# Two transformer blocks with linear and softmax attention and routed experts

A Trainium2 kernel in raw Bass, and a series of changes to it. Each change is traced through the code, then its result is given.

The kernel runs two blocks over 2048 tokens held as a `[128, 2048]` residual `xs`: convolutional linear attention followed by eight experts, then softmax attention followed by sixteen experts. Each engine has its own instruction stream, and named semaphores order every hand-over between them. PE writes projections, router logits, centred rows and expert products into eight PSUM banks, which the vector and scalar engines read out. The vector engine picks two experts per token and builds tables of tokens, items and destinations, from which GpSimd gathers rows by indirect DMA and PE loads its block and expert numbers. PSUM banks are reused many times, and where another engine reads the earlier contents, the reuse rests on a semaphore wait that shows they have been read.

## The inputs

The reference program's inputs, by name, type and shape:

~~~text
x: float32 [8, 128, 16, 16]
L0_conv_w_qkv: float32 [384, 128, 1, 1]
L0_conv_w_dw: float32 [384, 1, 5, 5]
L0_conv_w_pw: float32 [384, 8, 1, 1]
L0_conv_w_proj: float32 [128, 256, 1, 1]
L0_conv_bn_gamma: float32 [128]
L0_conv_bn_beta: float32 [128]
L0_conv_bn_mean: float32 [128]
L0_conv_bn_var: float32 [128]
L0_ffn_gate_w: float32 [8, 128]
L0_ffn_w1: float32 [8, 128, 512]
L0_ffn_b1: float32 [8, 512]
L0_ffn_w2: float32 [8, 512, 128]
L0_ffn_b2: float32 [8, 128]
L1_conv_wq: float32 [128, 128]
L1_conv_bq: float32 [128]
L1_conv_wk: float32 [128, 128]
L1_conv_bk: float32 [128]
L1_conv_wv: float32 [128, 128]
L1_conv_bv: float32 [128]
L1_conv_wo: float32 [128, 128]
L1_conv_bo: float32 [128]
L1_ffn_router_w: float32 [16, 128]
L1_ffn_gate_w: float32 [16, 128, 256]
L1_ffn_up_w: float32 [16, 128, 256]
L1_ffn_down_w: float32 [16, 256, 128]
~~~

## The kernel

This version passes the check below. Parts that the changes do not touch are left out, as marked.

~~~python
from contextlib import ExitStack
import concourse.bass as bass
from concourse import mybir
F32 = mybir.dt.float32
F16 = mybir.dt.float16
I32 = mybir.dt.int32
ALU = mybir.AluOpType
ACT = mybir.ActivationFunctionType
AX = mybir.AxisListType
C = 128
B, HW = 8, 16
S = HW * HW
T = B * S
CH = 512
NCH = T // CH
TT = T // 128
HD = 16
KS = 5
EDGE = KS // 2
G8 = 8
NG = 3 * C // G8
GT = C // G8
NH = C // HD
GU = 4
UPT = GT // GU
ORDER = (1, 2, 0)
UNITS = [(t, v) for t in ORDER for v in range(UPT)]
CWR = 3
STEPS = {12 + 5 * n // 2: (0, n) for n in range(B + 3)} | {4 * 2 * UPT + 6 + n: (1, n) for n in range(B + 1)}
MAPS_AHEAD = 4
LAST = len(UNITS) - 1
CONV_SENT = [16 * GU * len(UNITS) // 2 + (16 if i == LAST % 2 else 0) for i in range(2)]
E0, F0 = 8, 512
E1, F1 = 16, 256
M0 = F0 // 128
LN_C_EPS, LN_T_EPS, BN_EPS, DIV_EPS = 1e-6, 1e-5, 1e-5, 1e-15
W1_LOADS = 4
RING = 8
LOADS = 4
PE_FIRST = 6
UPS, HBUF, BEHIND = 4, 4, 4
EXPERT, BLOCK = 0, 1
NB = 2 * T // 128
def item_count(experts):
    return NB + experts - 1
NI0, NI1 = item_count(E0), item_count(E1)
def turned_by(n):
    return min(NB, 1 + 3 * n // 2, 4 + 9 * n // 8)
ATT_SCALE = float(C) ** -0.5
P_BANKS = (3, 6)
MASKED = -1e30
TAP = KS * HW + G8
TAP_PARTS = [(GT, GT + GU), (GT + GU, GT + 2 * GU), (GT + 2 * GU, 2 * GT), (2 * GT, 3 * GT), (0, GT)]
def metaformer(nc, x, x_tok, qkv_w, taps_in, late_w, w1, w2, b2, up1, down1, out):
    tok_dram = [nc.dram_tensor(f"tok{r}", (T, C), F32, kind="Internal").ap() for r in range(2)]
    y_dram = [nc.dram_tensor(f"y{r}", (2 * T, C), F32, kind="Internal").ap() for r in range(2)]
    ctx = ExitStack()
    with ctx:
        def sb(name, shape, dt=F32, own=ctx):
            return own.enter_context(nc.sbuf_tensor(name, shape, dt))
        def sem(name):
            return ctx.enter_context(nc.semaphore(name))
        bank = [ctx.enter_context(nc.psum_tensor(f"bank{i}", [128, CH], F32)) for i in range(8)]
        ident = sb("ident", [128, 128])
        center = sb("center", [128, 128])
        mean_w = sb("mean_w", [128, 1])
        ones = sb("ones", [128, 128])
        before = sb("before", [128, 128], F16)
        ones16 = sb("ones16", [128, 128], F16)
        place_id = sb("place_id", [128, 128, 2 * TT], F16)
        block_id = sb("block_id", [128, NB, 2 * TT], F16)
        low_high = sb("low_high", [128, 2, 2 * TT], I32)
        pair_id = sb("pair_id", [128, 2, TT], F16)
        tok_w = sb("tok_w", [128, 2, E1])
        end_cols = sb("end_cols", [128, 2, E1], F16)
        item_id = sb("item_id", [128, NI1])
        passed = sb("passed", [128, NI1, E1 - 1])
        blk16 = sb("blk16", [128, 128])
        rank = sb("rank", [128, E1])
        eps = sb("eps", [128, 3])
        act_scratch = sb("act_scratch", [128, 1])
        (W_Q, W_K, W_V, W_P0, W_P1, W_AQ, W_AK, W_AV, W_AO, W_SM) = range(10)
        wT = sb("wT", [128, 10, 128])
        wq_raw = sb("wq_raw", [128, 3, 128])
        SM = {n: i for i, n in enumerate(
            ["gamma", "beta", "mean", "var", "bq", "bk", "bv", "bo"])}
        ROUT0, ROUT1 = 8, 8 + E0
        B1ROW = ROUT1 + E1
        SMROWS = B1ROW + E0 * M0
        bn = sb("bn", [128, 4])
        bvo = sb("bvo", [128, 1])
        def vec(name):
            return wT[:, W_SM, SM[name]:SM[name] + 1]
        xs = sb("xs", [128, T])
        wide = sb("wide", [128, 2 * T])
        xn, xc = wide[:, 0:T], wide[:, T:2 * T]
        y_acc = wide
        ln_sq = sb("ln_sq", [128, T])
        ln_r = sb("ln_r", [128, 2, TT])
        tok_ss = sb("tok_ss", [128, TT])
        tok_std = sb("tok_std", [128, TT])
        x_stat = sb("x_stat", [128, TT, 6])
        x_mv = sb("x_mv", [128, TT, 2])
        tok_inv = sb("tok_inv", [128, TT])
        att = [xc, ln_sq]
        rt = [sb(f"rt{i}", [128, TT, E1]) for i in range(3)]
        hots = sb("hots", [128, 2, E1, TT])
        chosen = sb("chosen", [128, E1, TT], F16)
        tiles_in = sb("tiles_in", [128, 2, 128], F16)
        ends = sb("ends", [128, E1])
        item = sb("item", [128, 5, NI1])
        beyond = sb("beyond", [128, NI1, E1 - 1])
        col_id = sb("col_id", [128, 1])
        rv = sb("rv", [128, 8, TT])
        slot_i = sb("slot_i", [128, 2 * TT], I32)
        slot_parts = sb("slot_parts", [128, 2, 2 * TT], I32)
        place = sb("place", [128, 2, 2, TT], F16)
        pair_w = sb("pair_w", [128, 2, TT])
        dest = [sb(f"dest{r}", [128, NB], I32) for r in range(2)]
        token = [sb(f"token{r}", [128, NB], I32) for r in range(2)]
        items = [sb(f"items{r}", [1, 2, NI1 + 1], I32) for r in range(2)]
# ... lines 122 to 144 left out
        mid_ctx.close()
        w_up0 = sb("w_up0", [128, E0 * F0], F32, moe_ctx)
        w_down0 = sb("w_down0", [128, E0 * M0 * C], F32, moe_ctx)
        b2_all = sb("b2_all", [128, E0 * C], F32, moe_ctx)
        hot_ctx = ExitStack()
        place_hot = sb("place_hot", [128, 128, 2 * TT], F16, hot_ctx)
# ... lines 151 to 188 left out
        wov_mm, wov_out = sem("wov_mm"), sem("wov_out")
        tok_logits, tok_sqd = sem("tok_logits"), sem("tok_sqd")
        tok_root, tok_scale = sem("tok_root"), sem("tok_scale")
        rt_mask, rt_prefix, rt_place, rt_value = sem("rt_mask"), sem("rt_prefix"), sem("rt_place"), sem("rt_value")
        rt_weights, rt_totals, rt_tiles_in = sem("rt_weights"), sem("rt_totals"), sem("rt_tiles_in")
        acc_zero = sem("acc_zero")
        rt_inverse, rt_table = sem("rt_inverse"), sem("rt_table")
        rows_mm, rows_copied = sem("rows_mm"), sem("rows_copied")
        rows_out = [sem("rows_out0"), sem("rows_out1")]
# ... lines 198 to 221 left out
        def nd_bank(i):
            return 6 + i % 2 if i < B else (6, 7, 3)[(i - B) % 3]
# ... lines 224 to 235 left out
                engine.wait_ge(conv_mm, u - CWR + 1)
            engine.tensor_tensor(
                cw[:, u % CWR, i, :, :].rearrange("p k (o x) -> p k o x", x=HW),
                taps[:, g, KS * HW:TAP].unsqueeze(1).unsqueeze(3).broadcast_to([128, KS, G8, HW]),
                taps[:, g, 0:KS * HW].rearrange("p (k x) -> p k x", x=HW).unsqueeze(2)
                .broadcast_to([128, KS, G8, HW]),
                ALU.mult).then_inc(cw_built[i % 2], 1)
        IN_BOUNDS = "experts are counts of E - 1 comparisons, and a block is an item's number less its expert, kept in range"
        def item_values(which, r, what, NI, most, v, upto):
            while len(v) < min(upto, NI):
                n = len(v)
                v += engine_values(which, items[r][0:1, what, n:min(n + LOADS, NI)], most)
        def engine_values(which, table, most):
            return nc.values_load_multi_w_load_instructions(
                table, engines=(which,), min_val=0, max_val=most,
                skip_runtime_bounds_check_because=IN_BOUNDS)[1]
        HEAD_BANKS = ((0, 1, 2, 3), (7, 5, 4, 6), (2, 3, 7, 5))
        ROW_BANKS = ((6, 7, 2, 3), (3, 6, 4, 5))
        LOGIT_BANKS = ((0, 1), (7, 2))
        SLOT_BANKS = ((4, 5), (0, 1))
        Q_LEAD = 4
        def row_tile(r, i):
            return bank[ROW_BANKS[r][i // 4]][:, (i % 4) * 128:(i % 4 + 1) * 128]
        def chunk(t, c, n=CH):
            return t[:, c * n:(c + 1) * n]
        def y_load(queue, r, k):
            queue.wait_ge(moe[r].scattered, 16 * NB)
            for c in range(NCH):
                queue.dma_start(chunk((xc, ln_sq)[k], c).rearrange("p (t c) -> p t c", c=C),
                                y_dram[r][k * T + c * CH:k * T + (c + 1) * CH, :]
                                .rearrange("(t p) c -> p t c", p=128)).then_inc(y_in[c], 16)
        @block.sync
        def _(sp):
            def x_load(c):
                sp.dma_start(chunk(xs, c), chunk(x, c)).then_inc(x_in, 16)
            def xt_load(c):
                sp.dma_start(chunk(xc, c), chunk(x_tok, c)).then_inc(xt_in[c], 16)
# ... lines 273 to 307 left out
            sp.wait_ge(x1_ready, NCH)
            sp.dma_start(b2_all[:, :], b2.rearrange("(a e) f -> a (e f)", a=1).broadcast_to([128, E0 * C]))\
                .then_inc(moe_w[0], 16)
            rows_store(0)
# ... lines 312 to 319 left out
            for c in range(NCH):
                sp.wait_ge(x_moe, NCH + c + 1)
                sp.dma_start(chunk(out, c), chunk(xs, c)).then_inc(stored, 16)
            sp.wait_ge(stored, 16 * NCH)
        @block.gpsimd
        def _(pool):
# ... lines 326 to 383 left out
            def moe_pool(r, E):
# ... lines 385 to 387 left out
                pool.wait_ge(rows_out[r], 16 * NCH)
                pool.wait_ge(rt_table, 4 * r + 1)
                for j in range(NB):
                    if j >= RING:
                        pool.wait_ge(m.turned, j - RING + 1)
                    pool.indirect_dma_start(
                        out=x_rows[:, j % RING, :], out_offset=None, in_=tok_dram[r],
                        in_offset=bass.IndirectOffsetOnAxis(ap=token[r][:, j:j + 1], axis=0))\
                        .then_inc(gathered[j % RING], 16)
                pool.wait_ge(rt_table, 4 * r + 4)
                for s in range(NB):
                    pool.wait_ge(m.y, s + E)
# ... lines 400 to 403 left out
            def join(c):
                pool.wait_ge(y_weighed, 4 * c + 4)
                pool.wait_ge(y_added, 4 * c + 4)
                pool.tensor_tensor(chunk(xs, c), chunk(xc, c), chunk(ln_sq, c), ALU.add).then_inc(x_moe, 1)
            def normalise(c):
                inv = ln_r[:, 1, 4 * c:4 * c + 4]
                pool.wait_ge(ln_inv, c + 1)
                pool.tensor_tensor(chunk(xc, c).rearrange("p (t c) -> p t c", c=C),
                                   chunk(xs, c).rearrange("p (t c) -> p t c", c=C),
                                   inv.unsqueeze(2).broadcast_to([128, 4, C]), ALU.mult).then_inc(ln_norm, 1)
            moe_pool(0, E0)
            for c in range(NCH + 1):
                if c < NCH:
# ... lines 417 to 421 left out
        def _(act):
            act.dma_start(wq_raw[:, :, :], qkv_w).then_inc(qkv_in, 16)
            def load_table(func):
                act.activation(act_scratch[:, :], eps[:, 0:1], func)
            def ln_root_of(c):
                act.wait_ge(ln_aggr, 4 * c + 4)
                act.activation(ln_r[:, 0, 4 * c:4 * c + 4], x_mv[:, 4 * c:4 * c + 4, 1], ACT.Sqrt, bias=eps[:, 0:1])\
                    .then_inc(ln_root, 1)
# ... lines 430 to 504 left out
            def token_scales(r):
                E = (E0, E1)[r]
# ... lines 507 to 521 left out
            def router_exp(r):
                act.wait_ge(rt_diff, r + 1)
                act.activation(rv[:, 3, :], rv[:, 2, :], ACT.Exp).then_inc(rt_exp, 1)
            def token_rows(r):
                for i in range(TT):
                    if i == 0:
                        act.wait_ge(tok_scale, r + 1)
                    act.activation(ln_sq[:, i * 128:(i + 1) * 128], row_tile(r, i), ACT.Copy,
                                   scale=tok_inv[:, i:i + 1]).then_inc(rows_copied, 1)
            def moe_act(r, E, NI):
                m = moe[r]
                if r == 0:
                    act.wait_ge(moe_w[0], 48)
                    act.wait_ge(rt_table, 2)
                else:
                    act.wait_ge(moe_w[1], 16 * 2 * W1_LOADS)
                    act.wait_ge(rt_table, 6)
                load_table((ACT.Gelu_apprx_tanh, ACT.Silu)[r])
                es = []
# ... lines 541 to 565 left out
            def weigh_first(r, c):
                for i in range(4 * c, 4 * c + 4):
                    if i % 4 == 0:
                        act.wait_ge(y_in[c], 32 * (r + 1))
                    act.activation(xc[:, i * 128:(i + 1) * 128], xc[:, i * 128:(i + 1) * 128], ACT.Copy,
                                   scale=pair_w[:, 0, i:i + 1]).then_inc(y_weighed, 1)
            def norm_columns(c):
                act.wait_ge(ln_turned, c + 1)
                act.activation(chunk(xn, c), bank[4 + c % 2][:, :], ACT.Copy).then_inc(ln_out, 1)
            def query_key_copy(c):
                for j, (dst, b) in enumerate(((sq_q, "bq"), (sq_k, "bk"))):
                    act.wait_ge(sq_qk_mm, 2 * c + j + 1)
                    act.activation(chunk(dst, c), bank[6 + j][:, :], ACT.Identity, bias=vec(b)).then_inc(sq_qk_out, 1)
            token_scales(0)
            token_rows(0)
            router_exp(0)
            moe_act(0, E0, NI0)
            load_table(ACT.Sqrt)
            y_load(act, 0, 1)
            act.wait_ge(rt_weights, 1)
            weigh_first(0, 0)
            weigh_first(0, 1)
            ln_root_of(0)
            weigh_first(0, 2)
            weigh_first(0, 3)
            norm_columns(0)
            ln_root_of(1)
            query_key_copy(0)
            ln_root_of(2)
            norm_columns(1)
            query_key_copy(1)
            ln_root_of(3)
            load_table(ACT.Exp)
            for c in (2, 3):
                norm_columns(c)
                query_key_copy(c)
            for i in range(B + 2):
                if i < B:
                    st = sq_st[:, i % 3, :, :]
                    act.wait_ge(sq_max, i + 1)
                    act.activation(st[:, 1, :], st[:, 0, :], ACT.Copy, scale=-ATT_SCALE).then_inc(sq_nmax, 1)
                    act.wait_ge(sq_nmax, i + 1)
                    if i >= 3:
                        act.wait_ge(sq_norm, 2 * (i - 2))
                    for j in range(2):
                        act.activation(sq_p[:, i % 3, j, :], bank[i % 3][:, j * S:(j + 1) * S], ACT.Exp,
                                       bias=st[:, 1, j:j + 1], scale=ATT_SCALE,
                                       accum_out=st[:, 2, j:j + 1]).then_inc(sq_exp, 1)
                if i >= 2:
# ... lines 615 to 621 left out
            token_scales(1)
            token_rows(1)
            router_exp(1)
            moe_act(1, E1, NI1)
# ... lines 626 to 630 left out
        def _(dve):
# ... lines 632 to 660 left out
            def divide(h, b):
                i = h * B + b
                nd = bank[nd_bank(i)][:, 0:2 * (128 + NH)].rearrange("p (j n) -> p j n", j=2)
                d0, d1 = den[:, i % 2, 0, :, :], den[:, i % 2, 1, :, :]
                dve.wait_ge(nd_mm, i + 1)
                dve.tensor_scalar(d0, nd[:, :, 128:128 + NH], DIV_EPS, None, ALU.add).then_inc(den_step, 1)
                dve.wait_ge(den_step, 2 * i + 1)
                dve.reciprocal(d1, d0).then_inc(den_step, 1)
                dve.wait_ge(den_step, 2 * i + 2)
                if i >= 2:
                    dve.wait_ge(att_turned, i - 1)
                dve.tensor_tensor(att_rows[:, i % 2, :, :].rearrange("p j (h d) -> p j h d", d=HD),
                                  nd[:, :, 0:128].rearrange("p j (h d) -> p j h d", d=HD),
                                  d1.unsqueeze(3).broadcast_to([128, 2, NH, HD]), ALU.mult)\
                    .then_inc(att_div, 1)
# ... lines 676 to 679 left out
            for s in range(GU * len(UNITS)):
# ... lines 681 to 685 left out
                if s == 11:
                    dve.wait_ge(w_in, 16)
                    dve.wait_ge(router_mm, 1)
                    dve.tensor_copy(tok_w[:, 0, 0:E0], bank[7][:, 0:E0])
                    dve.tensor_copy(tok_w[:, 1, 0:E1], bank[7][:, E0:E0 + E1])
                    dve.tensor_copy(wT[:, W_AQ:W_AK + 1, :],
                                    bank[7][:, 128:384].rearrange("p (j q) -> p j q", j=2))
# ... lines 693 to 714 left out
            dve.wait_ge(x_in, 16 * NCH)
            dve.tensor_scalar(xs[:, :], xs[:, :], bn[:, 3:4], None, ALU.add).then_inc(bn_step, 1)
            n_rt = [0]
            def step(ins):
                n_rt[0] += 1
                ins.then_inc(rt_chain, 1)
                dve.wait_ge(rt_chain, n_rt[0])
            def token_inverse(r):
                dve.wait_ge(tok_root, 2 * r + 2)
                dve.reciprocal(tok_inv[:, :], tok_std[:, :]).then_inc(tok_scale, 1)
            def choice_views(r, E, a, b):
                l2, eq, sc = (t[:, a:b, 0:E] for t in rt)
                oh1, oh2 = (hots[:, k, 0:E, a:b].rearrange("p e t -> p t e") for k in range(2))
                m1, d, mx = (rv[:, k, a:b] for k in (0, 2, 4))
                rk = rank[:, 0:E].unsqueeze(1).broadcast_to([128, b - a, E])
                def per_e(v):
                    return v.unsqueeze(2).broadcast_to([128, b - a, E])
                return l2, eq, sc, oh1, oh2, m1, d, mx, rk, per_e
            def first_choice(r, E, a, b):
                l2, eq, sc, oh1, oh2, m1, d, mx, rk, per_e = choice_views(r, E, a, b)
                lg = bank[LOGIT_BANKS[r][2 * a // TT]][:, a * E:b * E].rearrange("p (t e) -> p t e", e=E)
                dve.wait_ge(tok_logits, (b // 8, 2 + b // 2)[r])
                step(dve.tensor_reduce(m1, lg, AX.X, ALU.max))
                step(dve.tensor_tensor(eq, lg, per_e(m1), ALU.subtract))
                if r == 0:
                    dve.wait_ge(tables, 15 + E1)
                step(dve.scalar_tensor_tensor(out=sc, in0=eq, scalar=0.0, in1=rk, op0=ALU.is_ge, op1=ALU.mult))
                step(dve.tensor_reduce(mx, sc, AX.X, ALU.max))
                step(dve.tensor_tensor(oh1, sc, per_e(mx), ALU.is_equal))
            def second_choice(r, E, a, b):
                l2, eq, sc, oh1, oh2, m1, d, mx, rk, per_e = choice_views(r, E, a, b)
                step(dve.scalar_tensor_tensor(out=l2, in0=oh1, scalar=MASKED, in1=eq, op0=ALU.mult, op1=ALU.add))
                step(dve.tensor_reduce(d, l2, AX.X, ALU.max))
                step(dve.tensor_tensor(l2, l2, per_e(d), ALU.subtract))
                step(dve.scalar_tensor_tensor(out=sc, in0=l2, scalar=0.0, in1=rk, op0=ALU.is_ge, op1=ALU.mult))
                step(dve.tensor_reduce(mx, sc, AX.X, ALU.max))
                step(dve.tensor_tensor(oh2, sc, per_e(mx), ALU.is_equal))
                dve.tensor_tensor(chosen[:, 0:E, a:b], hots[:, 0, 0:E, a:b], hots[:, 1, 0:E, a:b], ALU.add)\
                    .then_inc(rt_mask, 1)
            def router(r, E):
                first_choice(r, E, TT // 2, TT)
                second_choice(r, E, TT // 2, TT)
                d = rv[:, 2, :]
# ... lines 758 to 785 left out
                NI = item_count(E)
# ... lines 787 to 791 left out
                step(dve.tensor_copy(place_of[:, :], totals[:, 0:NB]))
                dve.tensor_scalar(token[r][:, :], place_of[:, :], T - 1, None, ALU.bitwise_and).then_inc(rt_table, 1)
                step(dve.tensor_reduce(e_f, gone, AX.X, ALU.add))
                dve.tensor_copy(items[r][:, EXPERT, 0:NI], item[0:1, 0, 0:NI]).then_inc(rt_table, 1)
                step(dve.tensor_tensor(b_f, item_id[:, 0:NI], e_f, ALU.subtract))
                step(dve.tensor_scalar(item[0:1, 2, 0:NI], item[0:1, 1, 0:NI], float(NB - 1), 128.0, ALU.min, ALU.mult))
                dve.tensor_tensor(items[r][:, BLOCK, 0:NI], item[0:1, 2, 0:NI], item[0:1, 0, 0:NI], ALU.add)\
                    .then_inc(rt_table, 1)
                dve.tensor_scalar(dest[r][:, :], place_of[:, :], 2 * T - 1, None, ALU.bitwise_and).then_inc(rt_table, 1)
            def item_masks(r, E):
                NI = item_count(E)
# ... lines 803 to 815 left out
            def moe_vector(r, E, NI, w_up):
                m = moe[r]
                UP = (F0, 2 * F1)[r]
                dve.wait_ge(moe_w[r], 16 * (3, 2 * W1_LOADS)[r])
                dve.wait_ge(rt_table, 4 * (r + 1))
                place = []
                dve.wait_ge(acc_zero, r + 1)
# ... lines 823 to 861 left out
            def moe_sum(r, c):
                dve.wait_ge(y_in[c], 32 * (r + 1))
                dve.wait_ge(y_turned, NCH * r + c + 1)
                for i in range(4 * c, 4 * c + 4):
                    rows = slice(i * 128, (i + 1) * 128)
                    dve.scalar_tensor_tensor(out=ln_sq[:, rows], in0=ln_sq[:, rows], scalar=pair_w[:, 1, i:i + 1],
                                             in1=bank[c][:, (i % 4) * 128:(i % 4 + 1) * 128],
                                             op0=ALU.mult, op1=ALU.add).then_inc(y_added, 1)
            def join_last(c):
                dve.wait_ge(y_weighed, TT + 4 * c + 4)
                dve.wait_ge(y_added, TT + 4 * c + 4)
                dve.tensor_tensor(chunk(xs, c), chunk(xc, c), chunk(ln_sq, c), ALU.add).then_inc(x_moe, 1)
            def ln_stats_of(c):
                dve.wait_ge(x_moe, c + 1)
                for i in range(4 * c, 4 * c + 4):
                    dve.bn_stats(x_stat[:, i, :], xs[:, i * 128:(i + 1) * 128]).then_inc(ln_stats, 1)
                for i in range(4 * c, 4 * c + 4):
                    dve.wait_ge(ln_stats, i + 1)
                    dve.bn_aggr(x_mv[:, i, :], x_stat[:, i, :]).then_inc(ln_aggr, 1)
            def ln_inverse(c):
                dve.wait_ge(ln_root, c + 1)
                dve.reciprocal(ln_r[:, 1, 4 * c:4 * c + 4], ln_r[:, 0, 4 * c:4 * c + 4]).then_inc(ln_inv, 1)
            def value_rows(c):
                dve.wait_ge(sq_v_mm, c + 1)
                dve.tensor_copy(sq_vT[:, 4 * c:4 * c + 4, :],
                                bank[c][:, :].rearrange("p (j q) -> p j q", j=4)).then_inc(sq_v_out, 1)
            for n in range(B + 6):
                if n >= 7 and n % 2 == 1:
                    c = (n - 7) // 2
                    dve.wait_ge(proj_mm, c + 1)
                    if c == 0:
                        dve.wait_ge(bn_step, 6)
                    dve.scalar_tensor_tensor(out=chunk(xs, c), in0=bank[c][:, :], scalar=bn[:, 2:3],
                                             in1=chunk(xs, c), op0=ALU.mult, op1=ALU.add).then_inc(x1_ready, 1)
                    if c == 2:
                        first_choice(0, E0, 0, TT // 2)
                    if c == 3:
                        second_choice(0, E0, 0, TT // 2)
                if n < B:
                    divide(1, n)
            router(0, E0)
            moe_vector(0, E0, NI0, w_up0)
            dve.wait_ge(rt_weights, 1)
            for c in range(NCH + 2):
                if c < NCH:
                    moe_sum(0, c)
                if 1 <= c <= NCH:
                    ln_stats_of(c - 1)
                if c >= 3:
                    value_rows(c - 3)
                if 1 <= c <= NCH:
                    ln_inverse(c - 1)
            for i in range(B + 3):
                if i < B:
                    dve.wait_ge(sq_s, i + 1)
                    dve.tensor_reduce(sq_st[:, i % 3, 0, :], bank[i % 3][:, :].rearrange("p (j m) -> p j m", j=2),
                                      AX.X, ALU.max).then_inc(sq_max, 1)
                if i == 0:
                    value_rows(3)
                if 1 <= i <= B:
                    k = i - 1
                    st = sq_st[:, k % 3, :, :]
                    dve.wait_ge(sq_exp, 2 * k + 2)
                    dve.reciprocal(st[:, 3, :], st[:, 2, :]).then_inc(sq_inv, 1)
                    dve.wait_ge(sq_inv, k + 1)
                    if k >= 2:
                        dve.wait_ge(sq_turned, k - 1)
                    for j in range(2):
                        dve.tensor_scalar(sq_pn[:, k % 2, j, :], sq_p[:, k % 3, j, :],
                                          st[:, 3, j:j + 1], None, ALU.mult).then_inc(sq_norm, 1)
                if 3 <= i < B + 3:
                    k = i - 3
                    image = xs[:, k * S:(k + 1) * S]
                    dve.wait_ge(sq_mm, k + 1)
                    dve.tensor_scalar(image, bank[4 + k % 2][:, 0:S], bvo[:, :], None, ALU.add).then_inc(x3_ready, 1)
                if i == B - 1:
                    first_choice(1, E1, 0, TT // 2)
                if i == B:
                    second_choice(1, E1, 0, TT // 2)
# ... lines 941 to 949 left out
        def _(pe):
            pe.wait_ge(norm_consts, 9)
            def keep_clock(b, n):
                for _ in range(n):
                    pe.matmul(bank[b][:, :], ident[:, :], ones[:, :].unsqueeze(1).broadcast_to([128, 4, 128]),
                              start=True, stop=True)
# ... lines 956 to 1009 left out
            def num_den(h, b):
                i = h * B + b
                pe.wait_ge(kv_masked, i + 1)
                if i == 1:
                    pe.wait_ge(wov_out, 1)
                if h == 1:
                    pe.wait_ge(q_copied, b + 1)
                if i == B + 2:
                    pe.wait_ge(kv_copied, 2 * B)
                elif i >= 2:
                    pe.wait_ge(att_div, i - 1 if i < B + 2 else i - 2)
                n = 128 + NH
                for j in range(2):
                    mm = pe.matmul(bank[nd_bank(i)][:, j * n:(j + 1) * n],
                                   q_rows[:, b, 8 * j:8 * j + 8, :], kvm[:, b, :],
                                   start=True, stop=True)
                mm.then_inc(nd_mm, 1)
            def turn_rows(h, b):
                i = h * B + b
                pe.wait_ge(att_div, i + 1)
                pe.wait_ge(kv_masked, min(i + 2, (h + 1) * B))
                if i >= 2:
                    pe.wait_ge(att_out, i - 1)
                for j in range(2):
                    mm = pe.transpose(bank[4 + (i + 1) % 2][:, S + j * 128:S + (j + 1) * 128],
                                      att_rows[:, i % 2, j, :], ident[:, :])
                mm.then_inc(att_turned, 1)
            stages = (turn_kv, kv_product, num_den, turn_rows)
            for s in range(GU * len(UNITS)):
                if 2 <= s < 2 + NCH:
                    head(2, s - 2)
                if s == 10:
                    pe.wait_ge(w_in, 16)
                    pe.wait_ge(head_a, 3 * NCH)
                    pe.matmul(bank[7][:, 0:E0 + E1], center[:, :], wT[:, W_SM, ROUT0:ROUT0 + E0 + E1],
                              start=True, stop=True)
                    pe.matmul(bank[7][:, 128:384], center[:, :], wT[:, W_AQ:W_AK + 1, :].rearrange("p j q -> p (j q)"),
# ... lines 1047 to 1076 left out
                    mm = pe.matmul(bank[b][:, i * 128 + y0 * B:i * 128 + y1 * B], cw[:, u % CWR, i, k, :],
                                   cmap[:, t, v * GU + i, (y0 + k - EDGE) * B:(y1 + k - EDGE) * B],
                                   start=(k == EDGE), stop=(k == 4))
                if i == GU - 1 or u == LAST:
                    mm.then_inc(conv_mm, 1)
            pe.wait_ge(att_out, B)
            pe.wait_ge(kv_copied, 2 * B)
            for c in (2, 1, 0):
                if c < 2:
                    pe.wait_ge(conv_copied, LAST + GU - c)
                pe.matmul(bank[c][:, :], wT[:, W_P0, :], chunk(att[0], c), start=True, stop=False)
            for i in range(2):
                pe.wait_ge(conv_sent[i], CONV_SENT[i])
            def token_logits(r, a, b):
                E = (E0, E1)[r]
                pe.wait_ge((x1_ready, x3_ready)[r], b // (4, 2)[r])
                for i in range(a, b):
                    mm = pe.matmul(bank[LOGIT_BANKS[r][2 * i // TT]][:, i * E:(i + 1) * E], xs[:, i * 128:(i + 1) * 128],
                                   tok_w[:, r, 0:E], start=True, stop=True)
                mm.then_inc(tok_logits, 1)
            def token_rows(r, g):
                for i in range(4 * g, 4 * g + 4):
                    mm = pe.matmul(row_tile(r, i), xs[:, i * 128:(i + 1) * 128], center[:, :], start=True, stop=True)
                mm.then_inc(rows_mm, 1)
            pe.wait_ge(router_out, 1)
            for n in range(B + 4):
                if n < B:
                    num_den(1, n)
                if 2 <= n < B + 2:
                    turn_rows(1, n - 2)
                if n == B + 2:
                    token_logits(0, 0, 8)
                    token_rows(0, 0)
                if n >= 5 and n % 2 == 1:
                    c = (n - 5) // 2
                    if c == 3:
                        pe.wait_ge(att_div, 2 * B - 2)
                        pe.matmul(bank[c][:, :], wT[:, W_P0, :], chunk(att[0], c), start=True, stop=False)
                    pe.wait_ge(att_out, B + 2 * c + 2)
                    pe.matmul(bank[c][:, :], wT[:, W_P1, :], chunk(att[1], c), start=False, stop=True)\
                        .then_inc(proj_mm, 1)
            def slots(r, E):
                totals, slot = (bank[b] for b in SLOT_BANKS[r])
                if r == 0:
                    token_rows(0, 1)
                    token_logits(0, 8, 16)
                else:
                    token_logits(1, 14, 16)
                    token_rows(1, 0)
                    token_rows(1, 1)
                token_rows(r, 2)
                token_rows(r, 3)
                keep_clock(SLOT_BANKS[r][1], 2)
                nh = TT * E // 128
                pe.wait_ge(rt_mask, 2 * r + 2)
                for h in range(nh):
                    mm = pe.matmul(totals[:, h * 128:(h + 1) * 128],
                                   chosen[:, 8 * h:8 * h + 8, :].rearrange("p e t -> p (e t)"), ones16[:, :],
                                   start=True, stop=True)
                mm.then_inc(rt_totals, 1)
                pe.matmul(slot[:, 0:TT * E], before[:, :], chosen[:, 0:E, :].rearrange("p e t -> p (e t)"),
                          start=True, stop=False)
                pe.wait_ge(rt_tiles_in, r + 1)
                for g in range(nh):
                    for h in range(g + 1):
                        pe.matmul(slot[:, g * 128:(g + 1) * 128], tiles_in[:, h, :],
                                  (before if g == h else ones16)[:, :], start=False, stop=(h == nh - 1))
                for h in range(nh):
                    mm = pe.matmul(slot[:, 256:256 + E], tiles_in[:, h, :], end_cols[:, h, 0:E],
                                   start=(h == 0), stop=(h == nh - 1))
                mm.then_inc(rt_prefix, 1)
                pe.wait_ge(rt_value, r + 1)
                for i in range(2 * TT):
                    if i % TT == 0:
                        pe.wait_ge(rt_place, 2 * r + i // TT + 1)
                    mm = pe.matmul(totals[:, 0:NB], place_hot[:, :, i], block_val[:, 0:NB, i],
                                   start=(i == 0), stop=(i == 2 * TT - 1))
                mm.then_inc(rt_inverse, 1)
                pe.wait_ge(rows_copied, TT * (r + 1))
                keep_clock(2, 2)
            def moe_tensor(r, E, NI, w_down):
                m = moe[r]
                K = (M0, 2)[r]
                UP = (F0, 2 * F1)[r]
                pe.wait_ge(rt_table, 4 * r + 3)
                pe.wait_ge(moe_w[r], 16 * (3, 2 * W1_LOADS)[r])
                pe.wait_ge(rows_copied, TT * (r + 1))
                place = []
                for n in range(NI + BEHIND):
                    item_values(mybir.EngineType.PE, r, BLOCK, NI, (NB - 1) * C + E - 1, place,
                                LOADS * (n + PE_FIRST))
                    if 0 <= n - 1 < NI:
                        j = n - 1
                        pe.wait_ge(m.w, j + 1)
                        pe.wait_ge(m.x_copied, min(j + 1, NB))
                        if j >= UPS:
                            pe.wait_ge(m.h_in, j - UPS + 1)
                        for i in range(UP // 128):
                            mm = pe.matmul(bank[2 + j % UPS][:, i * 128:(i + 1) * 128],
                                           w_block[:, j % 3, i * 128:(i + 1) * 128],
                                           x_cols[:, bass.ds(place[j] & ((NB - 1) * C), 128)],
                                           start=True, stop=True)
                        mm.then_inc(m.up, 1)
                    for k in range(turned_by(n - 1) if n else 0, turned_by(n)):
                        pe.wait_ge(gathered[k % RING], 16 * ((r * NB + k) // RING) + 16)
                        if k >= 2:
                            pe.wait_ge(m.x_copied, k - 1)
                        pe.transpose(bank[k % 2][:, 0:128], x_rows[:, k % RING, :], ident[:, :]).then_inc(m.turned, 1)
                    if n >= BEHIND:
                        j = n - BEHIND
                        ej = place[j] & (E - 1)
                        pe.wait_ge((m.act, m.h_in)[r], j + 1)
                        if j >= 2:
                            pe.wait_ge(m.y, j - 1)
                        for i in range(K):
                            mm = pe.matmul(bank[6 + j % 2][:, 0:C], h_cols[:, j % HBUF, i * 128:(i + 1) * 128],
                                           w_down[:, bass.ds(ej * (K * C) + i * C, C)],
                                           start=(i == 0), stop=(i == K - 1))
                        mm.then_inc(m.down, 1)
            def turn_residual():
                for i in range(TT):
                    mm = pe.transpose(bank[i // 4][:, (i % 4) * 128:(i % 4 + 1) * 128],
                                      xs[:, i * 128:(i + 1) * 128], ident[:, :])
                    if i % 4 == 3:
                        mm.then_inc(y_turned, 1)
            slots(0, E0)
            moe_tensor(0, E0, NI0, w_down0)
            turn_residual()
            keep_clock(4, 4)
            def queries_keys(c):
                pe.wait_ge(ln_out, c + 1)
                for j in range(2):
                    if c >= 1:
                        pe.wait_ge(sq_qk_out, 2 * (c - 1) + j + 1)
                    pe.matmul(bank[6 + j][:, :], wT[:, W_AQ + j, :], chunk(xn, c),
                              start=True, stop=True).then_inc(sq_qk_mm, 1)
            def values(c):
                for i in range(4 * c, 4 * c + 4):
                    mm = pe.matmul(bank[c][:, (i % 4) * 128:(i % 4 + 1) * 128], xn[:, i * 128:(i + 1) * 128],
                                   wT[:, W_AV, :], start=True, stop=True)
                mm.then_inc(sq_v_mm, 1)
            def scores(b):
                pe.wait_ge(sq_qk_out, 2 * (b // 2) + 2)
                if b < 3:
                    pe.wait_ge(sq_v_out, b + 1)
                if b >= 3:
# ... lines 1223 to 1228 left out
            def turn_p(b):
                pe.wait_ge(sq_norm, 2 * (b + 1))
                if b == 0:
                    pe.wait_ge(sq_v_out, 4)
                if b >= 2:
                    pe.wait_ge(sq_copied, b - 1)
                for j in range(2):
                    for m in range(2):
                        mm = pe.transpose(bank[P_BANKS[b % 2]][:, m * S + j * 128:m * S + (j + 1) * 128],
                                          sq_pn[:, b % 2, j, m * 128:(m + 1) * 128], ident[:, :])
                mm.then_inc(sq_turned, 1)
            def weigh_v(b):
                if b >= 2:
                    pe.wait_ge(x3_ready, b - 1)
                for j in range(2):
                    pe.matmul(bank[4 + b % 2][:, j * 128:(j + 1) * 128],
                              xs[:, b * S + j * 128:b * S + (j + 1) * 128], ident[:, :], start=(j == 0), stop=False)
                pe.wait_ge(sq_copied, b + 1)
                for m in range(2):
                    mm = pe.matmul(bank[4 + b % 2][:, 0:S], sq_vT[:, 2 * b + m, :], sq_pT[:, b % 2, m, :],
                                   start=False, stop=(m == 1))
                mm.then_inc(sq_mm, 1)
            turn_norm(0)
            queries_keys(0)
            for c in range(1, NCH):
                turn_norm(c)
                values(c - 1)
                queries_keys(c)
            scores(0)
            values(3)
            for i in range(B + 3):
                if 1 <= i < B:
                    scores(i)
                if 2 <= i < B + 2:
                    turn_p(i - 2)
                if 3 <= i < B + 3:
                    weigh_v(i - 3)
                if i >= 4:
                    token_logits(1, 2 * i - 8, 2 * i - 6)
            slots(1, E1)
            moe_tensor(1, E1, NI1, w_down1)
            turn_residual()
_INS = ['x', 'L0_conv_w_qkv', 'L0_conv_w_dw', 'L0_conv_w_pw', 'L0_conv_w_proj', 'L0_conv_bn_gamma',
        'L0_conv_bn_beta', 'L0_conv_bn_mean', 'L0_conv_bn_var', 'L0_ffn_gate_w', 'L0_ffn_w1', 'L0_ffn_b1',
        'L0_ffn_w2', 'L0_ffn_b2', 'L1_conv_wq', 'L1_conv_bq', 'L1_conv_wk', 'L1_conv_bk', 'L1_conv_wv',
        'L1_conv_bv', 'L1_conv_wo', 'L1_conv_bo', 'L1_ffn_router_w', 'L1_ffn_gate_w', 'L1_ffn_up_w',
        'L1_ffn_down_w']
def _laid_out(np, x, w_qkv, w_dw, w_pw, w_proj, bn_gamma, bn_beta, bn_mean, bn_var, gate_w, w1, b1, w2, b2,
              wq, bq, wk, bk, wv, bv, wo, bo, router_w, gate_ws, up_ws, down_ws):
    x_c = x.transpose(1, 0, 2, 3).reshape(C, T)
    x_tok = x.transpose(0, 2, 3, 1).reshape(TT, 128, C).transpose(1, 0, 2).reshape(128, T)
    qkv = w_qkv.reshape(NH, 3, HD, C).transpose(3, 1, 0, 2).reshape(C, 3, 128)
    dw = w_dw.reshape(NG, G8, KS, KS)
    pw = w_pw.reshape(NG, G8, G8)
    order = [(g // 2) * 6 + 2 * t + g % 2 for t in range(3) for g in range(GT)]
    taps = np.zeros((G8, HW, NG, TAP), np.float32)
# ... lines 1285 to 1291 left out
    rows = [v.reshape(1, C) for v in (bn_gamma, bn_beta, bn_mean, bn_var, bq, bk, bv, bo)]
    small = np.concatenate(rows + [gate_w, router_w, b1.reshape(E0 * M0, 128)])
    late[:, 6, 0:small.shape[0]] = small.T
    return {
        "x_c": x_c, "x_tok": x_tok, "qkv": qkv, "taps": taps.reshape(128, NG, TAP), "late": late,
        "w1": w1.transpose(1, 0, 2).reshape(C, E0 * F0),
        "w2": w2.reshape(E0, M0, 128, C).transpose(2, 0, 1, 3).reshape(128, E0 * M0 * C),
        "b2": b2,
        "up1": np.stack([gate_ws, up_ws], axis=1).transpose(2, 0, 1, 3).reshape(C, E1 * 2 * F1),
        "down1": down_ws.reshape(E1, 2, 128, C).transpose(2, 0, 1, 3).reshape(128, E1 * 2 * C),
    }
def kernel(**inputs):
# ... lines 1304 to 1309 left out
    for name, a in _laid_out(_np, *(_np.asarray(inputs[n]) for n in _INS)).items():
        a = _np.ascontiguousarray(a)
        arrays[f"in_{name}_dram"] = a
        args.append(nc.dram_tensor(f"in_{name}_dram", a.shape, _mybir.dt.from_np(a.dtype), kind="ExternalInput").ap())
    args.append(nc.dram_tensor("out_dram", (C, T), F32, kind="ExternalOutput").ap())
# ... lines 1315 to 1319 left out
~~~

## The check

Each version is built for the chip and then run in the instruction-level simulator with its race detector on. The run must end, and the outputs must be finite and agree with the reference within bounds. A version can fail by a data race (a PSUM bank conflict among them), a semaphore race, a deadlock, NaN or inf, wrong values, a read of memory that it has not written, or a refusal by the build. The simulator fills memory that was never written with NaN and refuses most reads of bytes that still belong to an earlier tile.

## Change 1, to the kernel above

~~~diff
--- before.py
+++ after.py
@@ -893,9 +893,9 @@
                         dve.wait_ge(bn_step, 6)
                     dve.scalar_tensor_tensor(out=chunk(xs, c), in0=bank[c][:, :], scalar=bn[:, 2:3],
                                              in1=chunk(xs, c), op0=ALU.mult, op1=ALU.add).then_inc(x1_ready, 1)
+                    if c == 1:
+                        first_choice(0, E0, 0, TT // 2)
                     if c == 2:
-                        first_choice(0, E0, 0, TT // 2)
-                    if c == 3:
                         second_choice(0, E0, 0, TT // 2)
                 if n < B:
                     divide(1, n)
~~~

The vector engine now calls `first_choice` for the first half of the first router's tokens after residual chunk 1, and `second_choice` after chunk 2, each one chunk earlier. Two things are to be checked: whether the `tok_logits` count that `first_choice` awaits can arrive from `x1_ready` at 2 alone, and whether `bank[0]` has been read as projection output before `token_logits(0, 0, 8)` overwrites it.

PE calls `token_logits(0, 0, 8)` at n = 10, behind `pe.wait_ge((x1_ready, x3_ready)[r], b // (4, 2)[r])`, which is 2. The residuals of chunks 0 and 1 run at vector n = 7 and 9, both ahead of the moved call. The second awaits `proj_mm` at 2, so PE has ended its n = 7, since matmuls complete in program order (the Trainium skill, "TensorE: Matmul & The Clock Gate"). For n = 8 and 9 PE awaits `att_div` at 16, from `divide(1, 7)` at vector n = 7; `kv_masked` at 16, already met in `num_den(1, 7)`; and `att_out` at 14, for rows transposed by n = 7. `first_choice` awaits 8 // 8 = 1, which this call gives on its last tile.

Tiles 0 to 7 fill columns 0 to 63 of `bank[0]`. Its projection output is read by the chunk 0 residual, whose increment is the first of the two in `x1_ready`. Until `rt_mask` reaches 2, PE then writes banks 6, 3, 7, 1, 2 and 5 only. The logits stay undisturbed while they are read.

Verdict: it passes the check.

Result: the version passed the check.

## Change 2, on top of change 1

~~~diff
--- before.py
+++ after.py
@@ -250,8 +250,8 @@
                 table, engines=(which,), min_val=0, max_val=most,
                 skip_runtime_bounds_check_because=IN_BOUNDS)[1]
         HEAD_BANKS = ((0, 1, 2, 3), (7, 5, 4, 6), (2, 3, 7, 5))
-        ROW_BANKS = ((6, 7, 2, 3), (3, 6, 4, 5))
-        LOGIT_BANKS = ((0, 1), (7, 2))
+        ROW_BANKS = ((0, 1, 2, 3), (2, 3, 6, 4))
+        LOGIT_BANKS = (4, 7)
         SLOT_BANKS = ((4, 5), (0, 1))
         Q_LEAD = 4
         def row_tile(r, i):
@@ -732,8 +732,8 @@
                 return l2, eq, sc, oh1, oh2, m1, d, mx, rk, per_e
             def first_choice(r, E, a, b):
                 l2, eq, sc, oh1, oh2, m1, d, mx, rk, per_e = choice_views(r, E, a, b)
-                lg = bank[LOGIT_BANKS[r][2 * a // TT]][:, a * E:b * E].rearrange("p (t e) -> p t e", e=E)
-                dve.wait_ge(tok_logits, (b // 8, 2 + b // 2)[r])
+                lg = bank[LOGIT_BANKS[r]][:, a * E:b * E].rearrange("p (t e) -> p t e", e=E)
+                dve.wait_ge(tok_logits, (b // 4, NCH + b // 2)[r])
                 step(dve.tensor_reduce(m1, lg, AX.X, ALU.max))
                 step(dve.tensor_tensor(eq, lg, per_e(m1), ALU.subtract))
                 if r == 0:
@@ -1091,7 +1091,7 @@
                 E = (E0, E1)[r]
                 pe.wait_ge((x1_ready, x3_ready)[r], b // (4, 2)[r])
                 for i in range(a, b):
-                    mm = pe.matmul(bank[LOGIT_BANKS[r][2 * i // TT]][:, i * E:(i + 1) * E], xs[:, i * 128:(i + 1) * 128],
+                    mm = pe.matmul(bank[LOGIT_BANKS[r]][:, i * E:(i + 1) * E], xs[:, i * 128:(i + 1) * 128],
                                    tok_w[:, r, 0:E], start=True, stop=True)
                 mm.then_inc(tok_logits, 1)
             def token_rows(r, g):
@@ -1104,8 +1104,10 @@
                     num_den(1, n)
                 if 2 <= n < B + 2:
                     turn_rows(1, n - 2)
+                if n == B + 1:
+                    token_logits(0, 0, 4)
                 if n == B + 2:
-                    token_logits(0, 0, 8)
+                    token_logits(0, 4, 8)
                     token_rows(0, 0)
                 if n >= 5 and n % 2 == 1:
                     c = (n - 5) // 2
@@ -1118,8 +1120,9 @@
             def slots(r, E):
                 totals, slot = (bank[b] for b in SLOT_BANKS[r])
                 if r == 0:
+                    token_logits(0, 8, 12)
                     token_rows(0, 1)
-                    token_logits(0, 8, 16)
+                    token_logits(0, 12, 16)
                 else:
                     token_logits(1, 14, 16)
                     token_rows(1, 0)
~~~

Each router's logits move to one bank, the row banks are reassigned, and the first router's logits are issued and counted in four groups of four tiles. Two things are to be checked: whether `bank[4]` is free of earlier contents still needed when `token_logits(0, 0, 4)` writes it, and whether each `tok_logits` threshold in `first_choice` equals the increments issued through its last tile.

`turn_rows(1, 7)` has i = 15 and transposes into `bank[4 + (i + 1) % 2]`, which is `bank[4]`, columns 256 to 511. PE issues it at n = 9, and `token_logits(0, 0, 4)` follows at once into columns 0 to 31 of that bank. The transposed rows must still be copied out by another engine, as PE cannot read PSUM. `att_out` counts those copies: `turn_rows` awaits i - 1 = 14, which reaches i = 13, and 16 is first awaited at n = 11, for c = 3.

Ahead of the logits stands only `x1_ready` at 4 // 4 = 1. That increment precedes `divide(1, 7)` on the vector engine, whose `att_div` `turn_rows(1, 7)` awaited, so it is already there. The logit write and the copy's read of `bank[4]` are unordered. Disjoint columns do not help: the Trainium skill's "PSUM — Partial Sum Buffer" makes any shared bank and quadrant a collision.

The thresholds do hold. Four calls give 1 to 4 against b // 4 = 2 and 4, and pairs of tiles then give 8 and 12.

Verdict: it fails with a data race.

Result: the version failed with a data race.

~~~text
PsumBankConflict: PSUM bank conflict (core 0): Activation READ(bank4) and the earlier PE WRITE(bank4) both use PSUM bank 4, partitions 0-31, and nothing orders them: the earlier instruction is PE instruction #443 and engine Activation is only synchronized with PE instructions through #439. Two engines may not access one 2048-byte PSUM bank within the same 32-partition quadrant at the same time, reads included and whether or not their bytes overlap (here partitions 0-127 on PE and 0-127 on Activation): the bank is one single-ported RAM per partition and the hardware does not arbitrate. On trn2 the NEFF runs to completion and NRT reports TRAINIUM_NC_ERROR_TYPE_PSUM_COLLISION (NRT_EXEC_COMPLETED_WITH_ERR, code 1004), a colliding read can return corrupted data and a colliding Activation or DVE write is mostly dropped; measured for every pairing of a PE write, an Activation read or write and a DVE read or write in one block, clean across quadrants and across banks. Order the two with a semaphore wait, or put them on different banks. (neuron-cc's scheduler fences such pairs, in a pass concourse does not run; Tile serializes the accesses to each PSUM bank.)
[cut]
~~~

## Change 3, on top of change 1

~~~diff
--- before.py
+++ after.py
@@ -250,8 +250,8 @@
                 table, engines=(which,), min_val=0, max_val=most,
                 skip_runtime_bounds_check_because=IN_BOUNDS)[1]
         HEAD_BANKS = ((0, 1, 2, 3), (7, 5, 4, 6), (2, 3, 7, 5))
-        ROW_BANKS = ((6, 7, 2, 3), (3, 6, 4, 5))
-        LOGIT_BANKS = ((0, 1), (7, 2))
+        ROW_BANKS = ((0, 1, 2, 3), (2, 3, 6, 4))
+        LOGIT_BANKS = (4, 7)
         SLOT_BANKS = ((4, 5), (0, 1))
         Q_LEAD = 4
         def row_tile(r, i):
@@ -590,11 +590,11 @@
             weigh_first(0, 3)
             norm_columns(0)
             ln_root_of(1)
+            ln_root_of(2)
             query_key_copy(0)
-            ln_root_of(2)
+            ln_root_of(3)
             norm_columns(1)
             query_key_copy(1)
-            ln_root_of(3)
             load_table(ACT.Exp)
             for c in (2, 3):
                 norm_columns(c)
@@ -732,8 +732,8 @@
                 return l2, eq, sc, oh1, oh2, m1, d, mx, rk, per_e
             def first_choice(r, E, a, b):
                 l2, eq, sc, oh1, oh2, m1, d, mx, rk, per_e = choice_views(r, E, a, b)
-                lg = bank[LOGIT_BANKS[r][2 * a // TT]][:, a * E:b * E].rearrange("p (t e) -> p t e", e=E)
-                dve.wait_ge(tok_logits, (b // 8, 2 + b // 2)[r])
+                lg = bank[LOGIT_BANKS[r]][:, a * E:b * E].rearrange("p (t e) -> p t e", e=E)
+                dve.wait_ge(tok_logits, (b // 4, NCH + b // 2)[r])
                 step(dve.tensor_reduce(m1, lg, AX.X, ALU.max))
                 step(dve.tensor_tensor(eq, lg, per_e(m1), ALU.subtract))
                 if r == 0:
@@ -902,15 +902,15 @@
             router(0, E0)
             moe_vector(0, E0, NI0, w_up0)
             dve.wait_ge(rt_weights, 1)
-            for c in range(NCH + 2):
+            for c in range(NCH + 1):
                 if c < NCH:
                     moe_sum(0, c)
                 if 1 <= c <= NCH:
                     ln_stats_of(c - 1)
-                if c >= 3:
-                    value_rows(c - 3)
                 if 1 <= c <= NCH:
                     ln_inverse(c - 1)
+            for c in range(NCH - 1):
+                value_rows(c)
             for i in range(B + 3):
                 if i < B:
                     dve.wait_ge(sq_s, i + 1)
@@ -1091,7 +1091,7 @@
                 E = (E0, E1)[r]
                 pe.wait_ge((x1_ready, x3_ready)[r], b // (4, 2)[r])
                 for i in range(a, b):
-                    mm = pe.matmul(bank[LOGIT_BANKS[r][2 * i // TT]][:, i * E:(i + 1) * E], xs[:, i * 128:(i + 1) * 128],
+                    mm = pe.matmul(bank[LOGIT_BANKS[r]][:, i * E:(i + 1) * E], xs[:, i * 128:(i + 1) * 128],
                                    tok_w[:, r, 0:E], start=True, stop=True)
                 mm.then_inc(tok_logits, 1)
             def token_rows(r, g):
@@ -1118,8 +1118,9 @@
             def slots(r, E):
                 totals, slot = (bank[b] for b in SLOT_BANKS[r])
                 if r == 0:
+                    token_logits(0, 8, 12)
                     token_rows(0, 1)
-                    token_logits(0, 8, 16)
+                    token_logits(0, 12, 16)
                 else:
                     token_logits(1, 14, 16)
                     token_rows(1, 0)
@@ -1202,7 +1203,7 @@
             slots(0, E0)
             moe_tensor(0, E0, NI0, w_down0)
             turn_residual()
-            keep_clock(4, 4)
+            keep_clock(4, 20)
             def queries_keys(c):
                 pe.wait_ge(ln_out, c + 1)
                 for j in range(2):
~~~

Logit and row banks are reassigned, `tok_logits` thresholds and later logit groups change, `ln_root_of` and `value_rows` calls are reordered, and `keep_clock(4, ...)` lengthens. Two things are to be checked: whether `token_logits` calls supply every `tok_logits` count `first_choice` awaits before depending on later vector work, and whether each bank in the new `ROW_BANKS` has been read out before `token_rows` writes it.

`first_choice(0, E0, 0, TT // 2)` awaits `tok_logits` at 8 // 4 = 2. `token_logits(0, 0, 8)` gives 1, and the next comes from `token_logits(0, 8, 12)`, which awaits `x1_ready` at 3. The vector engine gives that in the chunk 2 residual, behind `first_choice`. The two engines would wait on each other, but PE meets this only in `slots`.

`token_rows(0, 0)` writes `bank[0]` behind `x1_ready` at 2, after the chunk 0 residual read it. Row groups 1, 2 and 3 write banks 1, 2 and 3 behind 3, 4 and 4. Those banks are read out.

The break comes earlier, at PE's n = 10. At n = 9 `turn_rows(1, 7)`, with i = 15, transposes into columns 256 to 511 of `bank[4]`. Another engine copies these rows out and counts it in `att_out`. PE has awaited only 14, and 16 waits for n = 11. `token_logits(0, 0, 8)` now writes `bank[4]` behind `x1_ready` at 2, which rests on `proj_mm` from n = 7. Nothing orders that write and the last copy's read.

Verdict: it fails with a data race.

Result: the version failed with a data race.

~~~text
PsumBankConflict: PSUM bank conflict (core 0): PE WRITE(bank4) and the earlier Activation READ(bank4) both use PSUM bank 4, partitions 0-31, and nothing orders them: the earlier instruction is Activation instruction #114 and engine PE is only synchronized with Activation instructions through #112. Two engines may not access one 2048-byte PSUM bank within the same 32-partition quadrant at the same time, reads included and whether or not their bytes overlap (here partitions 0-127 on Activation and 0-127 on PE): the bank is one single-ported RAM per partition and the hardware does not arbitrate. On trn2 the NEFF runs to completion and NRT reports TRAINIUM_NC_ERROR_TYPE_PSUM_COLLISION (NRT_EXEC_COMPLETED_WITH_ERR, code 1004), a colliding read can return corrupted data and a colliding Activation or DVE write is mostly dropped; measured for every pairing of a PE write, an Activation read or write and a DVE read or write in one block, clean across quadrants and across banks. Order the two with a semaphore wait, or put them on different banks. (neuron-cc's scheduler fences such pairs, in a pass concourse does not run; Tile serializes the accesses to each PSUM bank.)
[cut]
~~~

## Change 4, to the kernel above

~~~diff
--- before.py
+++ after.py
@@ -590,11 +590,11 @@
             weigh_first(0, 3)
             norm_columns(0)
             ln_root_of(1)
+            ln_root_of(2)
             query_key_copy(0)
-            ln_root_of(2)
+            ln_root_of(3)
             norm_columns(1)
             query_key_copy(1)
-            ln_root_of(3)
             load_table(ACT.Exp)
             for c in (2, 3):
                 norm_columns(c)
@@ -902,15 +902,15 @@
             router(0, E0)
             moe_vector(0, E0, NI0, w_up0)
             dve.wait_ge(rt_weights, 1)
-            for c in range(NCH + 2):
+            for c in range(NCH + 1):
                 if c < NCH:
                     moe_sum(0, c)
                 if 1 <= c <= NCH:
                     ln_stats_of(c - 1)
-                if c >= 3:
-                    value_rows(c - 3)
                 if 1 <= c <= NCH:
                     ln_inverse(c - 1)
+            for c in range(NCH - 1):
+                value_rows(c)
             for i in range(B + 3):
                 if i < B:
                     dve.wait_ge(sq_s, i + 1)
@@ -1202,7 +1202,7 @@
             slots(0, E0)
             moe_tensor(0, E0, NI0, w_down0)
             turn_residual()
-            keep_clock(4, 4)
+            keep_clock(4, 20)
             def queries_keys(c):
                 pe.wait_ge(ln_out, c + 1)
                 for j in range(2):
~~~

The scalar engine takes `ln_root_of(2)` and `ln_root_of(3)` earlier, the vector engine runs `value_rows` after its layer-norm loop, and `keep_clock` on `bank[4]` grows to 20 matmuls. Two things are to be checked: whether the waits among `ln_root_of`, `query_key_copy`, `ln_inverse` and `value_rows` form no cycle, and whether `bank[0]` to `bank[2]` keep their value rows until `value_rows` copies them.

`ln_root_of(c)` awaits `ln_aggr` at 4c + 4 from `ln_stats_of(c)`, which the vector engine issues behind `ln_inverse(c - 1)`, awaiting `ln_root` at c. The scalar engine still issues the roots as 0, 1, 2, 3, and all four `weigh_first` calls that `join` needs precede `ln_root_of(1)`. With `value_rows` moved out, that loop needs nothing from `query_key_copy` up to `ln_stats_of(3)`, so roots 2 and 3 can be served early. `query_key_copy(0)` needs `queries_keys(0)`, which awaits `ln_out` at 1 from `norm_columns(0)`, issued before it. `value_rows(0)` to `value_rows(2)` await `sq_v_mm` at 1 to 3 from `values`, which has no wait. PE's printed waits on `sq_v_out` begin in `scores(0)`, behind those calls. Every edge points forward.

`values(c)` writes `bank[c]`. For b below 3, `scores(b)` awaits `sq_v_out` at b + 1, which `value_rows(b)` gives after copying `bank[b]`. Meanwhile `queries_keys` writes banks 6 and 7 and `values(3)` writes `bank[3]`. The 20 matmuls of `keep_clock` all write `bank[4]`, ahead of every `values` call. The value rows survive until they are copied.

Verdict: it passes the check.

Result: the version passed the check.

## Change 5, on top of change 4

~~~diff
--- before.py
+++ after.py
@@ -1104,8 +1104,10 @@
                     num_den(1, n)
                 if 2 <= n < B + 2:
                     turn_rows(1, n - 2)
+                if n == B + 1:
+                    token_logits(0, 0, 4)
                 if n == B + 2:
-                    token_logits(0, 0, 8)
+                    token_logits(0, 4, 8)
                     token_rows(0, 0)
                 if n >= 5 and n % 2 == 1:
                     c = (n - 5) // 2
~~~

The call `token_logits(0, 0, 8)` is split into `token_logits(0, 0, 4)` one iteration earlier and `token_logits(0, 4, 8)` in the original place. Two things are to be checked: whether each `tok_logits` threshold in `first_choice`, for both routers, is reached only after all the logits it reads are written, and whether `bank[0]` has been read as projection output before the earlier call writes it.

`token_logits` increments once per call, so PE now gives 1 at n = 9 for tiles 0 to 3, 2 at n = 10 for tiles 4 to 7, and 3 in `slots`. `first_choice(0, E0, 0, TT // 2)` still awaits b // 8 = 1, yet its first `tensor_reduce` reads columns 0 to 63 of `bank[0]`, all eight tiles. The vector engine gets there after the chunk 2 residual, which awaits `proj_mm` at 3. PE gives that at the end of n = 9, behind the first call and ahead of the second.

Tiles 4 to 7 are then written at n = 10, to columns 32 to 63 of `bank[0]`, behind `x1_ready` at 2, which is already met. The reduce and those matmuls share the bank with no order, a collision by the Trainium skill's "PSUM — Partial Sum Buffer", and the reduce may take unwritten logits. The later thresholds, 2, 6 and 10, are each one call short as well, but are awaited afterwards.

The second place holds: the earlier call awaits `x1_ready` at 1, given by the chunk 0 residual that reads `bank[0]`.

Verdict: it fails with a data race.

Result: the version failed with a data race.

~~~text
PsumBankConflict: PSUM bank conflict (core 0): DVE READ(bank0) and the earlier PE WRITE(bank0) both use PSUM bank 0, partitions 0-31, and nothing orders them: the earlier instruction is PE instruction #448 and engine DVE is only synchronized with PE instructions through #444. Two engines may not access one 2048-byte PSUM bank within the same 32-partition quadrant at the same time, reads included and whether or not their bytes overlap (here partitions 0-127 on PE and 0-127 on DVE): the bank is one single-ported RAM per partition and the hardware does not arbitrate. On trn2 the NEFF runs to completion and NRT reports TRAINIUM_NC_ERROR_TYPE_PSUM_COLLISION (NRT_EXEC_COMPLETED_WITH_ERR, code 1004), a colliding read can return corrupted data and a colliding Activation or DVE write is mostly dropped; measured for every pairing of a PE write, an Activation read or write and a DVE read or write in one block, clean across quadrants and across banks. Order the two with a semaphore wait, or put them on different banks. (neuron-cc's scheduler fences such pairs, in a pass concourse does not run; Tile serializes the accesses to each PSUM bank.)
[cut]
~~~
